# A change to a kernel

A Trainium2 kernel in Tile for eight cores. Each change is traced through the code before it is run; then its result is given, and at the end why.

## The kernel

This version passes the check below.

~~~python
import numpy as np
import concourse.bass as bass
from concourse import mybir
from concourse.libnrt import PhysicalAddress, get_dma_mask_from_physical, logical_to_physical_core_id
from concourse.masks import make_identity
F32 = mybir.dt.float32
BF16 = mybir.dt.bfloat16
FP16 = mybir.dt.float16
I32 = mybir.dt.int32
I16 = mybir.dt.int16
ALU = mybir.AluOpType
ACT = mybir.ActivationFunctionType
AX = mybir.AxisListType
NG = 16
NE = 8
Y_LIM = 4.5
X_LIM = 5.5
def input_shard_spec():
    return {"x": (("core_a", "core_b"), None, None, None)}
def _tables():
    p = np.arange(128)
    c4, r = (p % 64) % 4, p // 64
    k = np.arange(9)
    base = np.zeros((128, 2, 9), np.float32)
    base[:, 0, :] = (r - 0.5)[:, None] + (k // 3 - 1)[None, :]
    base[:, 1, :] = (c4 - 1.5)[:, None] + (k % 3 - 1)[None, :]
    wc = np.zeros((128, 2), np.float32)
    wc[:, 0] = (p % 40) // 4 - 4.5
    wc[:, 1] = 4 * (p // 40) + p % 4 - 5.5
    msk = np.ones((2, 128, 20), np.float32)
    msk[0, :, 0:2] = 0.0
    msk[1, :, 18:20] = 0.0
    org = np.zeros((2, 128, 2, 16), np.float32)
    for hh in range(2):
        org[hh, :, 0, :] = 32 * hh + 2 * np.arange(16)[None, :]
        org[hh, :, 1, :] = (4 * ((p % 64) // 4))[:, None]
    return base, wc, msk, org
def kernel(tc, ins, outs):
    nc = tc.nc
    V, S, T, G, SP = nc.vector, nc.scalar, nc.tensor, nc.gpsimd, nc.sync
    x, out = ins["x"], outs[0]
    pid = nc.partition_id()
    h = pid % 2
    base_np, wc_np, msk_np, org_np = _tables()
    base_d = nc.inline_tensor(base_np, name="t_base")
    wc_d = nc.inline_tensor(wc_np, name="t_wc")
    msk_d = nc.inline_tensor(msk_np, name="t_msk")
    org_d = nc.inline_tensor(org_np, name="t_org")
    from contextlib import ExitStack
    with ExitStack() as st:
        cp = st.enter_context(tc.tile_pool(name="const", bufs=1))
        sp = st.enter_context(tc.tile_pool(name="small", bufs=2))
        dp = st.enter_context(tc.tile_pool(name="dram", bufs=1, space=bass.MemoryType.DRAM))
        pp = st.enter_context(tc.tile_pool(name="psum", bufs=1, space=bass.MemoryType.PSUM))
        wp = st.enter_context(tc.tile_pool(name="work", bufs=2))
        xpad = dp.tile([18, 40, 4, 256], BF16, name="xpad")
        co = dp.tile([NG, 3, 128, 9], FP16, name="co")
        cbd = dp.tile([4, NE * 512], BF16, name="cbd")
        xfull = dp.tile([4096, 256], BF16, name="xfull")
        X = cp.tile([128, 20, 256], BF16, name="X")
        xf = x[0]
        def rows(r0, n):
            return xf[bass.ds(r0, n), :, :].rearrange("(i r) c d -> (r c) i d", r=2)
        SP.dma_start(out=X[:, 0:2, :], in_=rows(28 * h, 4))
        SP.dma_start(out=X[:, 2:6, :], in_=rows(32 * h, 8))
        SP.dma_start(out=X[:, 6:10, :], in_=rows(32 * h + 8, 8))
        SP.dma_start(out=X[:, 10:14, :], in_=rows(32 * h + 16, 8))
        SP.dma_start(out=X[:, 14:18, :], in_=rows(32 * h + 24, 8))
        SP.dma_start(out=X[:, 18:20, :], in_=rows(28 * h + 32, 4))
        msk = cp.tile([128, 20], F32, name="msk")
        S.dma_start(out=msk[:], in_=msk_d[bass.ds(h, 1), :, :].rearrange("o p i -> (o p) i"))
        Wof = cp.tile([128, 18, 27], BF16, name="Wof")
        S.dma_start(out=Wof[:], in_=ins["L0_conv_offset_kernel"].rearrange("a b (h p) f -> p (a b h) f", p=128))
        ob = cp.tile([1, 27], BF16, name="ob")
        S.dma_start(out=ob[:], in_=ins["L0_conv_offset_bias"].rearrange("(o f) -> o f", o=1))
        base = cp.tile([128, 2, 9], F32, name="base")
        S.dma_start(out=base[:], in_=base_d[:, :, :])
        wcs = cp.tile([128, 2], F32, name="wcs")
        S.dma_start(out=wcs[:], in_=wc_d[:, :])
        nwc = cp.tile([128, 2], F32, name="nwc")
        G.tensor_scalar(nwc[:], wcs[:], -1.0, None, ALU.mult)
        ident = cp.tile([128, 128], BF16, name="ident")
        make_identity(nc, ident[:])
        ones = cp.tile([1, 128], BF16, name="ones")
        V.memset(ones[:], 1.0)
        onec = cp.tile([128, 1], BF16, name="onec")
        V.memset(onec[:], 1.0)
        zer = cp.tile([40, 4 * 256], BF16, name="zer")
        V.memset(zer[:], 0.0)
        G.dma_start(out=xpad[0].rearrange("r c d -> r (c d)"), in_=zer[:])
        G.dma_start(out=xpad[17].rearrange("r c d -> r (c d)"), in_=zer[:])
        Wc = cp.tile([128, 18, 256], BF16, name="Wc")
        G.dma_start(out=Wc[:], in_=ins["L0_conv_kernel"].rearrange("a b (h p) f -> p (a b h) f", p=128))
        cb_ = cp.tile([1, 256], BF16, name="cb_")
        G.dma_start(out=cb_[:], in_=ins["L0_conv_bias"].rearrange("(o f) -> o f", o=1))
        b1r = cp.tile([16, 128], BF16, name="b1r")
        G.dma_start(out=b1r[:], in_=ins["L0_ffn_b1"].rearrange("e (h p) -> (e h) p", p=128))
        b2 = cp.tile([8, 256], BF16, name="b2")
        G.dma_start(out=b2[:], in_=ins["L0_ffn_b2"][:, :])
        rwr = cp.tile([8, 256], BF16, name="rwr")
        G.dma_start(out=rwr[:], in_=ins["L0_ffn_router_w"][:, :])
        w1 = cp.tile([128, NE, 2, 256], BF16, name="w1")
        w2 = cp.tile([128, NE, 2, 256], BF16, name="w2")
        b1 = cp.tile([128, 16], F32, name="b1")
        rw = cp.tile([128, 2, 8], BF16, name="rw")
        mhalf = cp.tile([128, 8], F32, name="mhalf")
        V.memset(mhalf[:], -0.5)
        def rsqrt(var, n, eps, y):
            ve = sp.tile([128, n], F32, name=f"ve{n}")
            G.tensor_scalar(ve[:], var, eps, None, ALU.add)
            G.tensor_tensor(y, ve[:], mhalf[:, 0:n], ALU.pow)
        def layer_norm_tiles(src, dst, n, eps, mask):
            mv = sp.tile([128, n, 2], F32, name=f"mv{n}")
            for i in range(n):
                bs = sp.tile([128, 6], F32, name="bs")
                V.bn_stats(bs[:], src[:, i, :])
                V.bn_aggr(mv[:, i, :], bs[:])
            rstd = sp.tile([128, n], F32, name=f"rstd{n}")
            rsqrt(mv[:, :, 1], n, eps, rstd[:])
            if mask is not None:
                G.tensor_tensor(rstd[:], rstd[:], mask, ALU.mult)
            nm = sp.tile([128, n], F32, name=f"nm{n}")
            G.tensor_tensor(nm[:], mv[:, :, 0], rstd[:], ALU.mult)
            G.tensor_scalar(nm[:], nm[:], -1.0, None, ALU.mult)
            for i in range(n):
                S.activation(dst[:, i, :], src[:, i, :], ACT.Identity, bias=nm[:, i:i + 1], scale=rstd[:, i:i + 1])
        p1 = tc.tile_pool(name="p1", bufs=1)
        p1s = p1.__enter__()
        xnT = p1s.tile([128, 3, 2, 36, 64], BF16, name="xnT")
        G.memset(xnT[:, 0, :, :, 0:1], 0.0)
        G.memset(xnT[:, 2, :, :, 63:64], 0.0)
        cot = cp.tile([128, NG, 3, 9], FP16, name="cot")
        far = cp.tile([128, 4, 2], F32, name="far")
        def phase_a(ch, t0, t1, g0, g1):
            n = t1 - t0
            xn = p1s.tile([128, n, 256], BF16, name="xn", tag="xn", bufs=2)
            layer_norm_tiles(X[:, t0:t1, :], xn, n, 1e-6, msk[:, t0:t1])
            for i in range(n):
                for r in range(2):
                    (SP if r else G).dma_start(
                        out=xpad[1:17, 2 * (t0 + i) + r].rearrange("q c d -> q (c d)"),
                        in_=xn[64 * r:64 * r + 64, i, :])
            tiles = [i for i in range(t0, t1) if 1 <= i <= 18]
            nt = len(tiles)
            ro = 2 * tiles[0] - 2
            for hh in range(2):
                pt = pp.tile([128, nt, 128], BF16, name="pt", tag="cv", bufs=2)
                for m, i in enumerate(tiles):
                    T.transpose(pt[:, m, :], xn[:, i - t0, 128 * hh:128 * hh + 128], ident[:])
                S.copy(xnT[:, 1, hh, ro:ro + 2 * nt, :], pt[:].rearrange("p n (r c) -> p (n r) c", r=2))
                src = xnT[:, 1, hh, ro:ro + 2 * nt, :]
                V.tensor_copy(xnT[:, 0, hh, ro:ro + 2 * nt, 1:64], src[:, :, 0:63])
                V.tensor_copy(xnT[:, 2, hh, ro:ro + 2 * nt, 0:63], src[:, :, 1:64])
            m = g1 - g0
            po = pp.tile([128, m, 27], F32, name="po", tag="ph2", bufs=2)
            for g in range(g0, g1):
                T.matmul(po[:, g - g0, :], lhsT=ones[:], rhs=ob[:], start=True, stop=False)
                n = 0
                for k in range(9):
                    for hh in range(2):
                        n += 1
                        r0 = 2 * g + k // 3 + 1
                        T.matmul(po[:, g - g0, :], lhsT=xnT[:, k % 3, hh, r0:r0 + 2, :], rhs=Wof[:, 2 * k + hh, :],
                                 start=False, stop=(n == 18))
            V.tensor_tensor(cot[:, g0:g1, 0:2, :], po[:, :, 0:18].rearrange("p g (k a) -> p g a k", a=2),
                            base[:].rearrange("p (o a) k -> p o a k", o=1).broadcast_to([128, m, 2, 9]), ALU.add)
            th = sp.tile([128, m, 9], F32, name=f"th{m}")
            S.activation(th[:], po[:, :, 18:27], ACT.Tanh, scale=0.5)
            V.tensor_scalar(cot[:, g0:g1, 2, :], th[:], 0.5, 0.5, ALU.mult, ALU.add)
            SP.dma_start(out=co[g0:g1].rearrange("g a p k -> p (g a) k"), in_=cot[:, g0:g1].rearrange("p g a k -> p (g a) k"))
            ab = sp.tile([128, m, 2, 9], FP16, name=f"ab{m}")
            V.tensor_scalar(ab[:].bitcast(I16), cot[:, g0:g1, 0:2, :].bitcast(I16), 0x7FFF, None, ALU.bitwise_and)
            V.tensor_reduce(far[:, ch, :], ab[:].rearrange("p g a k -> p a g k"), axis=AX.XY, op=ALU.max)
        Ss, wins = {}, {}
        def prep(g):
            win = wp.tile([120, 16, 256], BF16, name="win", bufs=3)
            for d in range(3):
                SP.dma_start(out=win[40 * d:40 * d + 40],
                             in_=xpad[d:d + 16, 2 * g:2 * g + 10].rearrange("q r c d -> (r c) q d"))
            cob = wp.tile([128, 3, 1152], FP16, name="cob", bufs=3)
            SP.dma_start(out=cob[:].rearrange("p a t -> p (a t)"), in_=bass.AP(co.tensor, co[g].offset, [[0, 128], [1, 3456]]))
            V.tensor_scalar(cob[:, 0], cob[:, 0, :], wcs[:, 0:1], None, ALU.subtract)
            V.tensor_scalar(cob[:, 0].bitcast(I16), cob[:, 0].bitcast(I16), 0x7FFF, None, ALU.bitwise_and)
            V.tensor_scalar(cob[:, 0], cob[:, 0], 1.0, 1.0, ALU.min, ALU.subtract)
            S.activation(cob[:, 1], cob[:, 1], ACT.Abs, bias=nwc[:, 1:2])
            V.tensor_scalar(cob[:, 1], cob[:, 1], 1.0, 1.0, ALU.min, ALU.subtract)
            V.tensor_tensor(cob[:, 1], cob[:, 1], cob[:, 0], ALU.mult)
            V.tensor_tensor(cob[:, 1], cob[:, 1], cob[:, 2], ALU.mult)
            Ss[g], wins[g] = cob[:, 1].rearrange("p (r j c k) -> p r j c k", r=2, j=16, c=4), win
        bils = {}
        def hats(g):
            win, Sv = wins[g], Ss[g]
            bil = wp.tile([128, 2, 9, 128], BF16, name="bil")
            j0 = 0
            for nj in (6, 5, 5):
                for hh in range(2):
                    ph = pp.tile([128, 512], F32, name="ph", bufs=3)
                    ov = ph[:, 0:72 * nj].rearrange("p (k r j c) -> p r j c k", k=9, r=2, j=nj)
                    for jj in range(nj):
                        T.matmul(ov[:, :, jj], lhsT=win[:, j0 + jj, 128 * hh:128 * hh + 128],
                                 rhs=Sv[0:120, :, j0 + jj], start=True, stop=True)
                    bo = bil[:, hh].rearrange("p k (r q) -> p (k r) q", r=2)[:, :, 4 * j0:4 * (j0 + nj)]
                    src = ph[:, 0:72 * nj].rearrange("p (k q) -> p k q", q=4 * nj)
                    if hh == 1 and nj == 5:
                        V.tensor_copy(bo, src)
                    else:
                        S.copy(bo, src)
                j0 += nj
            bils[g] = bil
        def far_samples():
            with tc.tile_pool(name="slow", bufs=1) as fp, tc.tile_pool(name="slow2", bufs=2) as f2:
                org = fp.tile([128, 2, 16], F32, name="org")
                SP.dma_start(out=org[:], in_=org_d[bass.ds(h, 1)].rearrange("o p a g -> (o p) a g"))
                with tc.For_i(0, 16, 1) as it:
                    xi = f2.tile([128, 2, 256], BF16, name="xi")
                    SP.dma_start(out=xi[:], in_=xf[bass.ds(it * 4, 4), :, :].rearrange("(i r) c d -> (r c) i d", r=2))
                    xo = f2.tile([128, 2, 256], BF16, name="xo")
                    layer_norm_tiles(xi, xo, 2, 1e-6, None)
                    SP.dma_start(out=xfull[bass.ds(it * 256, 256), :].rearrange("(i p) d -> p i d", p=128), in_=xo[:])
                shp = [128, 16, 9]
                ft = lambda nm: fp.tile(shp, F32, name=nm)
                W, inw, pos = [[None] * 2, [None] * 2], [[None] * 2, [None] * 2], [[None] * 2, [None] * 2]
                for a, (sh, lo, hi) in enumerate(((0.5, -4.0, 5.0), (1.5, -4.0, 7.0))):
                    u, f0, tmp = ft(f"u{a}"), ft(f"f{a}"), ft(f"tmp{a}")
                    V.tensor_scalar(u[:], cot[:, :, a, :], 100.0, -100.0, ALU.min, ALU.max)
                    V.tensor_scalar(u[:], u[:], sh, None, ALU.add)
                    V.tensor_scalar(f0[:], u[:], -0.5, None, ALU.add)
                    V.tensor_scalar(f0[:], f0[:], 12582912.0, None, ALU.add)
                    V.tensor_scalar(f0[:], f0[:], -12582912.0, None, ALU.add)
                    for c in range(2):
                        if c:
                            V.tensor_scalar(f0[:], f0[:], 1.0, None, ALU.add)
                        w, iw, ps = ft(f"w{a}{c}"), ft(f"iw{a}{c}"), ft(f"ps{a}{c}")
                        V.tensor_tensor(w[:], u[:], f0[:], ALU.subtract)
                        V.tensor_scalar(tmp[:], w[:], -1.0, None, ALU.mult)
                        V.tensor_tensor(w[:], w[:], tmp[:], ALU.max)
                        V.tensor_scalar(w[:], w[:], -1.0, 1.0, ALU.mult, ALU.add)
                        V.tensor_scalar(w[:], w[:], 0.0, None, ALU.max)
                        V.tensor_scalar(iw[:], f0[:], lo, None, ALU.is_ge)
                        V.tensor_scalar(tmp[:], f0[:], hi, None, ALU.is_le)
                        V.tensor_tensor(iw[:], iw[:], tmp[:], ALU.mult)
                        V.tensor_tensor(ps[:], f0[:], org[:, a, :].rearrange("p (g o) -> p g o", o=1).broadcast_to(shp), ALU.add)
                        V.tensor_scalar(tmp[:], ps[:], 0.0, None, ALU.is_ge)
                        V.tensor_tensor(w[:], w[:], tmp[:], ALU.mult)
                        V.tensor_scalar(tmp[:], ps[:], 63.0, None, ALU.is_le)
                        V.tensor_tensor(w[:], w[:], tmp[:], ALU.mult)
                        V.tensor_scalar(ps[:], ps[:], 0.0, 63.0, ALU.max, ALU.min)
                        W[a][c], inw[a][c], pos[a][c] = w, iw, ps
                wt = fp.tile([128, 16, 36], F32, name="wt")
                ix = fp.tile([128, 16, 36], I32, name="ix")
                tq = ft("tq")
                for cy in range(2):
                    for cx in range(2):
                        sl = slice(9 * (2 * cy + cx), 9 * (2 * cy + cx) + 9)
                        V.tensor_tensor(tq[:], inw[0][cy][:], inw[1][cx][:], ALU.mult)
                        V.tensor_scalar(tq[:], tq[:], -1.0, 1.0, ALU.mult, ALU.add)
                        V.tensor_tensor(tq[:], tq[:], W[0][cy][:], ALU.mult)
                        V.tensor_tensor(tq[:], tq[:], W[1][cx][:], ALU.mult)
                        V.tensor_tensor(wt[:, :, sl], tq[:], cot[:, :, 2, :], ALU.mult)
                        V.scalar_tensor_tensor(tq[:], pos[0][cy][:], 64.0, pos[1][cx][:], ALU.mult, ALU.add)
                        V.tensor_copy(ix[:, :, sl], tq[:])
                with tc.For_i(0, 16, 1) as it:
                    wg = f2.tile([128, 36], F32, name="wg")
                    V.tensor_copy(wg[:], wt[:, bass.ds(it, 1), :].rearrange("p o q -> p (o q)"))
                    ig = f2.tile([128, 36], I32, name="ig")
                    V.tensor_copy(ig[:], ix[:, bass.ds(it, 1), :].rearrange("p o q -> p (o q)"))
                    pc = pp.tile([128, 256], F32, name="pcs", tag="y")
                    for k in range(9):
                        acc = None
                        for c in range(4):
                            q = 9 * c + k
                            gt = f2.tile([128, 256], BF16, name="gt")
                            G.indirect_dma_start(out=gt[:], out_offset=None, in_=xfull[:, :],
                                                 in_offset=bass.IndirectOffsetOnAxis(ap=ig[:, q:q + 1], axis=0))
                            na = f2.tile([128, 256], F32 if c < 3 else BF16, name="ac" if c < 3 else "acb")
                            if c == 0:
                                V.tensor_scalar(na[:], gt[:], wg[:, q:q + 1], None, ALU.mult)
                            else:
                                V.scalar_tensor_tensor(na[:], gt[:], wg[:, q:q + 1], acc[:], ALU.mult, ALU.add)
                            acc = na
                        ptf = pp.tile([128, 2, 128], BF16, name="ptf", tag="cv", bufs=2)
                        for hh in range(2):
                            T.transpose(ptf[:, hh, :], acc[:, 128 * hh:128 * hh + 128], ident[:])
                        sm = f2.tile([128, 2, 128], BF16, name="sm")
                        V.tensor_copy(sm[:], ptf[:])
                        for hh in range(2):
                            T.matmul(pc[:], lhsT=sm[:, hh, :], rhs=Wc[:, 2 * k + hh, :],
                                     start=(k == 0 and hh == 0), stop=(k == 8 and hh == 1))
                    xg = X[:, bass.ds(it + 2, 1), :].rearrange("p o d -> p (o d)")
                    V.tensor_tensor(xg, xg, pc[:], ALU.add)
        phase_a(0, 0, 6, 0, 3)
        G.dma_start(out=w1[:].rearrange("p e h f -> p (e h) f"), in_=ins["L0_ffn_w1"].rearrange("e (h p) f -> p (e h) f", p=128))
        G.dma_start(out=w2[:].rearrange("p e h f -> p (e h) f"), in_=ins["L0_ffn_w2"].rearrange("e (h p) f -> p (e h) f", p=128))
        phase_a(1, 6, 10, 3, 7)
        prep(0)
        phase_a(2, 10, 14, 7, 11)
        prep(1)
        phase_a(3, 14, 20, 11, 16)
        fm = sp.tile([128, 2], F32, name="fm")
        V.tensor_reduce(fm[:], far[:].rearrange("p c a -> p a c"), axis=AX.X, op=ALU.max)
        fy = sp.tile([128, 1], F32, name="fy")
        V.tensor_scalar(fy[:], fm[:, 0:1], X_LIM - Y_LIM, None, ALU.add)
        fb = sp.tile([128, 1], BF16, name="fb")
        V.tensor_tensor(fy[:], fy[:], fm[:, 1:2], ALU.max)
        V.tensor_scalar(fb[:], fy[:], X_LIM, None, ALU.is_gt)
        pf = pp.tile([1, 1], F32, name="pf", tag="y")
        T.matmul(pf[:], lhsT=onec[:], rhs=fb[:], start=True, stop=True)
        fi = sp.tile([1, 1], I32, name="fi")
        V.tensor_copy(fi[:], pf[:])
        flag = nc.values_load(fi[0:1, 0:1], min_val=0, max_val=128)
        pt = pp.tile([128, 3, 16], BF16, name="ptb", tag="cv", bufs=2)
        T.transpose(pt[:, 0, 0:16], b1r[:], ident[0:16, 0:16])
        T.transpose(pt[:, 1, 0:8], rwr[:, 0:128], ident[0:8, 0:8])
        T.transpose(pt[:, 2, 0:8], rwr[:, 128:256], ident[0:8, 0:8])
        V.tensor_copy(b1[:], pt[:, 0, :])
        V.tensor_copy(rw[:], pt[:, 1:3, 0:8])
        p1.__exit__(None, None, None)
        hats(0)
        hats(1)
        with tc.If(flag > 0):
            far_samples()
        mp = st.enter_context(tc.tile_pool(name="moe", bufs=2))
        O = [cp.tile([128, 4, 256], BF16, name=f"O{b}") for b in range(4)]
        EV = dp.tile([NG * 8, 128, 256], BF16, name="EV")
        state = {}
        def conv_ln(g):
            b, gb = g // 4, g % 4
            if gb == 0:
                state[b] = dict(
                    tokT=mp.tile([128, 2, 512], BF16, name="tokT"),
                    lg=sp.tile([128, 4, 8], F32, name="lg"),
                    basef=mp.tile([128, 4, 256], F32, name="basef"))
            s = state[b]
            bil = bils[g]
            pc = pp.tile([128, 256], F32, name="pc", tag="cv", bufs=2)
            T.matmul(pc[:], lhsT=ones[:], rhs=cb_[:], start=True, stop=False)
            for k in range(9):
                for hh in range(2):
                    T.matmul(pc[:], lhsT=bil[:, hh, k, :], rhs=Wc[:, 2 * k + hh, :], start=False, stop=(k == 8 and hh == 1))
            t = wp.tile([128, 256], F32, name="t")
            V.tensor_tensor(t[:], pc[:], X[:, g + 2, :], ALU.add)
            bs = sp.tile([128, 6], F32, name="bs2")
            mv = sp.tile([128, 2], F32, name="mv2")
            V.bn_stats(bs[:], t[:])
            V.bn_aggr(mv[:], bs[:])
            rstd = sp.tile([128, 1], F32, name="rstd2")
            rsqrt(mv[:, 1:2], 1, 1e-5, rstd[:])
            tok = wp.tile([128, 256], BF16, name="tok")
            V.tensor_scalar(tok[:], t[:], mv[:, 0:1], rstd[:], ALU.subtract, ALU.mult)
            G.tensor_tensor(s["basef"][:, gb, :], t[:], tok[:], ALU.add)
            pt = pp.tile([128, 2, 128], BF16, name="pt2", tag="cv", bufs=2)
            for hh in range(2):
                T.transpose(pt[:, hh, :], tok[:, 128 * hh:128 * hh + 128], ident[:])
            S.copy(s["tokT"][:, :, 128 * gb:128 * gb + 128], pt[:])
            pl = pp.tile([128, 8], F32, name="pl", tag="cv", bufs=2)
            for hh in range(2):
                T.matmul(pl[:], lhsT=s["tokT"][:, hh, 128 * gb:128 * gb + 128], rhs=rw[:, hh, :], start=(hh == 0), stop=(hh == 1))
            V.tensor_copy(s["lg"][:, gb, :], pl[:])
        def router(b):
            s = state[b]
            lg = s["lg"]
            m8 = sp.tile([128, 4, 8], F32, name="m8")
            for i in range(4):
                V.max(m8[:, i, :], lg[:, i, :])
            d = sp.tile([128, 4, 8], F32, name="d")
            bc = lambda ap: ap.broadcast_to([128, 4, 8])
            V.tensor_tensor(d[:], lg[:], bc(m8[:, :, 0:1]), ALU.subtract)
            th = sp.tile([128, 4, 8], F32, name="th2")
            S.activation(th[:], d[:], ACT.Tanh, scale=0.5)
            den = sp.tile([128, 4, 8], F32, name="den")
            V.tensor_scalar(den[:], th[:], -1.0, 1.0, ALU.mult, ALU.add)
            V.reciprocal(den[:], den[:])
            V.scalar_tensor_tensor(d[:], th[:], 1.0, den[:], ALU.add, ALU.mult)
            z = sp.tile([128, 4, 1], F32, name="z")
            V.tensor_reduce(z[:, :, 0], d[:], axis=AX.X, op=ALU.add)
            V.reciprocal(z[:], z[:])
            V.tensor_tensor(d[:], d[:], bc(z[:]), ALU.mult)
            mk = sp.tile([128, 4, 8], F32, name="mk")
            V.tensor_tensor(mk[:], lg[:], bc(m8[:, :, 1:2]), ALU.is_ge)
            V.tensor_tensor(d[:], d[:], mk[:], ALU.mult)
            V.tensor_reduce(z[:, :, 0], d[:], axis=AX.X, op=ALU.add)
            V.tensor_scalar(z[:], z[:], 1e-12, None, ALU.max)
            V.reciprocal(z[:], z[:])
            comb = sp.tile([128, 4, 8], BF16, name="comb")
            V.tensor_tensor(comb[:], d[:], bc(z[:]), ALU.mult)
            pt = pp.tile([8, 4, 128], BF16, name="pt3", tag="cv", bufs=2)
            for i in range(4):
                T.transpose(pt[:, i, :], comb[:, i, :], ident[:])
            combT = sp.tile([8, 512], BF16, name="combT")
            V.tensor_copy(combT[:], pt[:].rearrange("p a b -> p (a b)"))
            SP.dma_start(out=cbd[b].rearrange("(e t) -> e t", e=8), in_=combT[:])
            CB = mp.tile([128, NE, 512], BF16, name="CB", bufs=2)
            SP.dma_start(out=CB[:].rearrange("p e t -> p (e t)"), in_=bass.AP(cbd.tensor, cbd[b].offset, [[0, 128], [1, NE * 512]]))
            s["CB"], s["combT"] = CB, combT
        def moe(b):
            s = state[b]
            HS = []
            for e in range(NE):
                hs = mp.tile([128, 2, 512], BF16, name=f"HS{e}", bufs=1)
                HS.append(hs)
                for hh in range(2):
                    ph2 = pp.tile([128, 512], F32, name="ph2", bufs=2)
                    for dd in range(2):
                        T.matmul(ph2[:], lhsT=w1[:, e, dd, 128 * hh:128 * hh + 128], rhs=s["tokT"][:, dd, :], start=(dd == 0), stop=(dd == 1))
                    hg = wp.tile([128, 512], BF16, name="hg", bufs=3)
                    S.activation(hg[:], ph2[:], ACT.Gelu, bias=b1[:, 2 * e + hh:2 * e + hh + 1])
                    V.tensor_tensor(hs[:, hh, :], hg[:], s["CB"][:, e, :], ALU.mult)
            for i in range(4):
                py = pp.tile([128, 256], F32, name="py", tag="y")
                T.matmul(py[:], lhsT=s["combT"][:, 128 * i:128 * i + 128], rhs=b2[:], start=True, stop=False)
                for e in range(NE):
                    for hh in range(2):
                        T.matmul(py[:], lhsT=HS[e][:, hh, 128 * i:128 * i + 128], rhs=w2[:, e, hh, :], start=False, stop=(e == 7 and hh == 1))
                V.tensor_tensor(O[b][:, i, :], py[:], s["basef"][:, i, :], ALU.add)
        of = out.rearrange("a b c d -> (a b c d)").rearrange("(g p d) -> g p d", p=128, d=256)
        r0 = pid == 0
        pieces = [(0, 0, 4), (1, 0, 4), (2, 0, 4), (3, 0, 2), (3, 2, 4)]
        with tc.collective(replica_groups=[list(range(8))], shared_outs=[EV[:]], sems=len(pieces)) as cc:
            def send(n):
                b, i0, i1 = pieces[n]
                SP.dma_start(out=of[4 * b + i0:4 * b + i1].rearrange("g p d -> p g d"), in_=O[b][:, i0:i1, :], cond=r0)
                for arm in tc.SwitchCoreId([mybir.EngineType.Pool], n=128):
                    rank = arm.logical % 8
                    if rank == 0:
                        if n == 0:
                            cc.wait_entry_barrier(synchronizes=[EV[:]])
                        cc.wait_inc(cc.sems[n], 3 * 16 + 4 * 8, acquire=[EV[:]])
                        continue
                    dst = logical_to_physical_core_id(arm.logical - rank, arm.node_id_4)
                    pa = PhysicalAddress.from_phys(dst, node_id=arm.node_id_4)
                    g = 16 * rank + 4 * b
                    cc.remote_dma(EV[g + i0:g + i1].rearrange("g p d -> p g d"), O[b][:, i0:i1, :],
                                  remote_sem=cc.sems[n], pid=pa.pnc, routing_id=pa.rid,
                                  dma_engine_mask=get_dma_mask_from_physical(int(arm) % 128, dst))
            def collect(n):
                b, i0, i1 = pieces[n]
                sl = lambda t: t.rearrange("(r g) p d -> r g p d", r=8)[1:8, 4 * b + i0:4 * b + i1].rearrange("r g p d -> r (g p d)")
                SP.dma_start(out=sl(of), in_=sl(EV[:]), cond=r0)
            for g in range(NG):
                if g + 2 < NG:
                    prep(g + 2)
                if g > 1:
                    hats(g)
                conv_ln(g)
                if g % 4 == 3:
                    router(g // 4)
                if g in (5, 9):
                    moe(g // 4 - 1)
                    send(g // 4 - 1)
            moe(2)
            send(2)
            moe(3)
            send(3)
            send(4)
            for n in range(5):
                collect(n)
~~~

## The check

Each version is built for the chip and then run in the instruction-level simulator with its race detector on. The run must end, and the outputs must be finite and agree with the reference within bounds. A version can fail by a data race, a semaphore race, a deadlock, NaN or inf, wrong values, a read of memory that it has not written, or a refusal by the build. The simulator fills memory that was never written with NaN and refuses most reads of bytes that still belong to an earlier tile. Tile gives a tile its slot at its first write; tiles of one tag take their slots in the order in which the code first writes them, while other ready work may be reordered; a deadlock over slots is found when the kernel is built.

## Change 1, to the kernel above

~~~diff
--- before.py
+++ after.py
@@ -77,8 +77,14 @@
         S.dma_start(out=base[:], in_=base_d[:, :, :])
         wcs = cp.tile([128, 2], F32, name="wcs")
         S.dma_start(out=wcs[:], in_=wc_d[:, :])
-        nwc = cp.tile([128, 2], F32, name="nwc")
-        G.tensor_scalar(nwc[:], wcs[:], -1.0, None, ALU.mult)
+        cb_ = cp.tile([1, 256], BF16, name="cb_")
+        S.dma_start(out=cb_[:], in_=ins["L0_conv_bias"].rearrange("(o f) -> o f", o=1))
+        b1r = cp.tile([16, 128], BF16, name="b1r")
+        S.dma_start(out=b1r[:], in_=ins["L0_ffn_b1"].rearrange("e (h p) -> (e h) p", p=128))
+        b2 = cp.tile([8, 256], BF16, name="b2")
+        S.dma_start(out=b2[:], in_=ins["L0_ffn_b2"][:, :])
+        rwr = cp.tile([8, 256], BF16, name="rwr")
+        S.dma_start(out=rwr[:], in_=ins["L0_ffn_router_w"][:, :])
         ident = cp.tile([128, 128], BF16, name="ident")
         make_identity(nc, ident[:])
         ones = cp.tile([1, 128], BF16, name="ones")
@@ -89,26 +95,29 @@
         V.memset(zer[:], 0.0)
         G.dma_start(out=xpad[0].rearrange("r c d -> r (c d)"), in_=zer[:])
         G.dma_start(out=xpad[17].rearrange("r c d -> r (c d)"), in_=zer[:])
+        nwc = cp.tile([128, 2], F32, name="nwc")
         Wc = cp.tile([128, 18, 256], BF16, name="Wc")
-        G.dma_start(out=Wc[:], in_=ins["L0_conv_kernel"].rearrange("a b (h p) f -> p (a b h) f", p=128))
-        cb_ = cp.tile([1, 256], BF16, name="cb_")
-        G.dma_start(out=cb_[:], in_=ins["L0_conv_bias"].rearrange("(o f) -> o f", o=1))
-        b1r = cp.tile([16, 128], BF16, name="b1r")
-        G.dma_start(out=b1r[:], in_=ins["L0_ffn_b1"].rearrange("e (h p) -> (e h) p", p=128))
-        b2 = cp.tile([8, 256], BF16, name="b2")
-        G.dma_start(out=b2[:], in_=ins["L0_ffn_b2"][:, :])
-        rwr = cp.tile([8, 256], BF16, name="rwr")
-        G.dma_start(out=rwr[:], in_=ins["L0_ffn_router_w"][:, :])
         w1 = cp.tile([128, NE, 2, 256], BF16, name="w1")
         w2 = cp.tile([128, NE, 2, 256], BF16, name="w2")
         b1 = cp.tile([128, 16], F32, name="b1")
         rw = cp.tile([128, 2, 8], BF16, name="rw")
         mhalf = cp.tile([128, 8], F32, name="mhalf")
         V.memset(mhalf[:], -0.5)
-        def rsqrt(var, n, eps, y):
+        def rsqrt_pool(var, n, eps, y):
             ve = sp.tile([128, n], F32, name=f"ve{n}")
             G.tensor_scalar(ve[:], var, eps, None, ALU.add)
             G.tensor_tensor(y, ve[:], mhalf[:, 0:n], ALU.pow)
+        def rsqrt(var, n, eps, y):
+            ve = sp.tile([128, n], F32, name=f"rs_ve{n}")
+            V.tensor_scalar(ve[:], var, eps, None, ALU.add)
+            ii = sp.tile([128, n], I32, name=f"rs_i{n}")
+            V.tensor_scalar(ii[:], ve[:].bitcast(I32), 1, None, ALU.logical_shift_right)
+            V.tensor_scalar(y.bitcast(I32), ii[:], -1.0, float(0x5F3759DF), ALU.mult, ALU.add)
+            t = sp.tile([128, n], F32, name=f"rs_t{n}")
+            for _ in range(3):
+                V.tensor_tensor(t[:], y, y, ALU.mult)
+                V.scalar_tensor_tensor(t[:], t[:], -0.5, ve[:], ALU.mult, ALU.mult)
+                V.scalar_tensor_tensor(y, t[:], 1.5, y, ALU.add, ALU.mult)
         def layer_norm_tiles(src, dst, n, eps, mask):
             mv = sp.tile([128, n, 2], F32, name=f"mv{n}")
             for i in range(n):
@@ -118,12 +127,9 @@
             rstd = sp.tile([128, n], F32, name=f"rstd{n}")
             rsqrt(mv[:, :, 1], n, eps, rstd[:])
             if mask is not None:
-                G.tensor_tensor(rstd[:], rstd[:], mask, ALU.mult)
-            nm = sp.tile([128, n], F32, name=f"nm{n}")
-            G.tensor_tensor(nm[:], mv[:, :, 0], rstd[:], ALU.mult)
-            G.tensor_scalar(nm[:], nm[:], -1.0, None, ALU.mult)
+                V.tensor_tensor(rstd[:], rstd[:], mask, ALU.mult)
             for i in range(n):
-                S.activation(dst[:, i, :], src[:, i, :], ACT.Identity, bias=nm[:, i:i + 1], scale=rstd[:, i:i + 1])
+                V.tensor_scalar(dst[:, i, :], src[:, i, :], mv[:, i, 0:1], rstd[:, i:i + 1], ALU.subtract, ALU.mult)
         p1 = tc.tile_pool(name="p1", bufs=1)
         p1s = p1.__enter__()
         xnT = p1s.tile([128, 3, 2, 36, 64], BF16, name="xnT")
@@ -131,28 +137,39 @@
         G.memset(xnT[:, 2, :, :, 63:64], 0.0)
         cot = cp.tile([128, NG, 3, 9], FP16, name="cot")
         far = cp.tile([128, 4, 2], F32, name="far")
-        def phase_a(ch, t0, t1, g0, g1):
+        xns, pos = {}, {}
+        TS = [(0, 5), (5, 10), (10, 15), (15, 20)]
+        GS = [(0, 2), (2, 7), (7, 12), (12, 16)]
+        def a_ln(ch):
+            t0, t1 = TS[ch]
             n = t1 - t0
-            xn = p1s.tile([128, n, 256], BF16, name="xn", tag="xn", bufs=2)
+            xn = xns[ch] = p1s.tile([128, n, 256], BF16, name="xn", tag="xn", bufs=2)
             layer_norm_tiles(X[:, t0:t1, :], xn, n, 1e-6, msk[:, t0:t1])
             for i in range(n):
                 for r in range(2):
-                    (SP if r else G).dma_start(
+                    (G if r else SP).dma_start(
                         out=xpad[1:17, 2 * (t0 + i) + r].rearrange("q c d -> q (c d)"),
                         in_=xn[64 * r:64 * r + 64, i, :])
-            tiles = [i for i in range(t0, t1) if 1 <= i <= 18]
-            nt = len(tiles)
-            ro = 2 * tiles[0] - 2
+        def a_rows(ch):
+            tiles = [i for i in range(*TS[ch]) if 1 <= i <= 18]
+            return tiles, 2 * tiles[0] - 2, 2 * tiles[-1]
+        def a_tp(ch):
+            xn = xns[ch]
+            tiles, ro, re = a_rows(ch)
             for hh in range(2):
-                pt = pp.tile([128, nt, 128], BF16, name="pt", tag="cv", bufs=2)
+                pt = pp.tile([128, len(tiles), 128], BF16, name="pt", tag="cv", bufs=2)
                 for m, i in enumerate(tiles):
-                    T.transpose(pt[:, m, :], xn[:, i - t0, 128 * hh:128 * hh + 128], ident[:])
-                S.copy(xnT[:, 1, hh, ro:ro + 2 * nt, :], pt[:].rearrange("p n (r c) -> p (n r) c", r=2))
-                src = xnT[:, 1, hh, ro:ro + 2 * nt, :]
-                V.tensor_copy(xnT[:, 0, hh, ro:ro + 2 * nt, 1:64], src[:, :, 0:63])
-                V.tensor_copy(xnT[:, 2, hh, ro:ro + 2 * nt, 0:63], src[:, :, 1:64])
-            m = g1 - g0
-            po = pp.tile([128, m, 27], F32, name="po", tag="ph2", bufs=2)
+                    T.transpose(pt[:, m, :], xn[:, i - TS[ch][0], 128 * hh:128 * hh + 128], ident[:])
+                S.copy(xnT[:, 1, hh, ro:re, :], pt[:].rearrange("p n (r c) -> p (n r) c", r=2))
+        def a_sh(ch):
+            _, ro, re = a_rows(ch)
+            for hh in range(2):
+                src = xnT[:, 1, hh, ro:re, :]
+                V.tensor_copy(xnT[:, 0, hh, ro:re, 1:64], src[:, :, 0:63])
+                V.tensor_copy(xnT[:, 2, hh, ro:re, 0:63], src[:, :, 1:64])
+        def a_off(ch):
+            g0, g1 = GS[ch]
+            po = pos[ch] = pp.tile([128, g1 - g0, 27], F32, name="po", tag="ph2", bufs=2)
             for g in range(g0, g1):
                 T.matmul(po[:, g - g0, :], lhsT=ones[:], rhs=ob[:], start=True, stop=False)
                 n = 0
@@ -162,35 +179,42 @@
                         r0 = 2 * g + k // 3 + 1
                         T.matmul(po[:, g - g0, :], lhsT=xnT[:, k % 3, hh, r0:r0 + 2, :], rhs=Wof[:, 2 * k + hh, :],
                                  start=False, stop=(n == 18))
+        def a_co(ch):
+            g0, g1 = GS[ch]
+            m, po = g1 - g0, pos[ch]
+            th = sp.tile([128, m, 9], F32, name=f"th{m}")
+            S.activation(th[:], po[:, :, 18:27], ACT.Tanh, scale=0.5)
             V.tensor_tensor(cot[:, g0:g1, 0:2, :], po[:, :, 0:18].rearrange("p g (k a) -> p g a k", a=2),
                             base[:].rearrange("p (o a) k -> p o a k", o=1).broadcast_to([128, m, 2, 9]), ALU.add)
-            th = sp.tile([128, m, 9], F32, name=f"th{m}")
-            S.activation(th[:], po[:, :, 18:27], ACT.Tanh, scale=0.5)
             V.tensor_scalar(cot[:, g0:g1, 2, :], th[:], 0.5, 0.5, ALU.mult, ALU.add)
             SP.dma_start(out=co[g0:g1].rearrange("g a p k -> p (g a) k"), in_=cot[:, g0:g1].rearrange("p g a k -> p (g a) k"))
             ab = sp.tile([128, m, 2, 9], FP16, name=f"ab{m}")
             V.tensor_scalar(ab[:].bitcast(I16), cot[:, g0:g1, 0:2, :].bitcast(I16), 0x7FFF, None, ALU.bitwise_and)
             V.tensor_reduce(far[:, ch, :], ab[:].rearrange("p g a k -> p a g k"), axis=AX.XY, op=ALU.max)
-        Ss, wins = {}, {}
-        def prep(g):
-            win = wp.tile([120, 16, 256], BF16, name="win", bufs=3)
+        Ss, wins, cobs = {}, {}, {}
+        def fetch(g):
+            win = wins[g] = wp.tile([120, 16, 256], BF16, name="win", bufs=3)
             for d in range(3):
                 SP.dma_start(out=win[40 * d:40 * d + 40],
                              in_=xpad[d:d + 16, 2 * g:2 * g + 10].rearrange("q r c d -> (r c) q d"))
-            cob = wp.tile([128, 3, 1152], FP16, name="cob", bufs=3)
+            cob = cobs[g] = wp.tile([128, 3, 1152], FP16, name="cob", bufs=4)
             SP.dma_start(out=cob[:].rearrange("p a t -> p (a t)"), in_=bass.AP(co.tensor, co[g].offset, [[0, 128], [1, 3456]]))
+        def weights(g):
+            cob = cobs[g]
+            S.activation(cob[:, 1], cob[:, 1], ACT.Abs, bias=nwc[:, 1:2])
             V.tensor_scalar(cob[:, 0], cob[:, 0, :], wcs[:, 0:1], None, ALU.subtract)
             V.tensor_scalar(cob[:, 0].bitcast(I16), cob[:, 0].bitcast(I16), 0x7FFF, None, ALU.bitwise_and)
             V.tensor_scalar(cob[:, 0], cob[:, 0], 1.0, 1.0, ALU.min, ALU.subtract)
-            S.activation(cob[:, 1], cob[:, 1], ACT.Abs, bias=nwc[:, 1:2])
+            G.tensor_tensor(cob[:, 0], cob[:, 0], cob[:, 2], ALU.mult)
             V.tensor_scalar(cob[:, 1], cob[:, 1], 1.0, 1.0, ALU.min, ALU.subtract)
+        def weights2(g):
+            cob = cobs[g]
             V.tensor_tensor(cob[:, 1], cob[:, 1], cob[:, 0], ALU.mult)
-            V.tensor_tensor(cob[:, 1], cob[:, 1], cob[:, 2], ALU.mult)
-            Ss[g], wins[g] = cob[:, 1].rearrange("p (r j c k) -> p r j c k", r=2, j=16, c=4), win
+            Ss[g] = cob[:, 1].rearrange("p (r j c k) -> p r j c k", r=2, j=16, c=4)
         bils = {}
-        def hats(g):
+        def hats(g, fill=lambda: None):
             win, Sv = wins[g], Ss[g]
-            bil = wp.tile([128, 2, 9, 128], BF16, name="bil")
+            bil = bils[g] = wp.tile([128, 2, 9, 128], BF16, name="bil", bufs=3)
             j0 = 0
             for nj in (6, 5, 5):
                 for hh in range(2):
@@ -201,12 +225,13 @@
                                  rhs=Sv[0:120, :, j0 + jj], start=True, stop=True)
                     bo = bil[:, hh].rearrange("p k (r q) -> p (k r) q", r=2)[:, :, 4 * j0:4 * (j0 + nj)]
                     src = ph[:, 0:72 * nj].rearrange("p (k q) -> p k q", q=4 * nj)
-                    if hh == 1 and nj == 5:
+                    if hh == 1:
                         V.tensor_copy(bo, src)
                     else:
                         S.copy(bo, src)
+                    if hh == 1 and j0 < 11:
+                        fill()
                 j0 += nj
-            bils[g] = bil
         def far_samples():
             with tc.tile_pool(name="slow", bufs=1) as fp, tc.tile_pool(name="slow2", bufs=2) as f2:
                 org = fp.tile([128, 2, 16], F32, name="org")
@@ -288,14 +313,38 @@
                                      start=(k == 0 and hh == 0), stop=(k == 8 and hh == 1))
                     xg = X[:, bass.ds(it + 2, 1), :].rearrange("p o d -> p (o d)")
                     V.tensor_tensor(xg, xg, pc[:], ALU.add)
-        phase_a(0, 0, 6, 0, 3)
-        G.dma_start(out=w1[:].rearrange("p e h f -> p (e h) f"), in_=ins["L0_ffn_w1"].rearrange("e (h p) f -> p (e h) f", p=128))
-        G.dma_start(out=w2[:].rearrange("p e h f -> p (e h) f"), in_=ins["L0_ffn_w2"].rearrange("e (h p) f -> p (e h) f", p=128))
-        phase_a(1, 6, 10, 3, 7)
-        prep(0)
-        phase_a(2, 10, 14, 7, 11)
-        prep(1)
-        phase_a(3, 14, 20, 11, 16)
+        ms = st.enter_context(tc.manual_schedule())
+        for k in range(3):
+            SP.dma_start(out=Wc[:, 6 * k:6 * k + 6, :], in_=ins["L0_conv_kernel"][k].rearrange("b (h p) f -> p (b h) f", p=128))
+        a_ln(0)
+        a_tp(0)
+        a_ln(1)
+        a_sh(0)
+        a_tp(1)
+        a_off(0)
+        a_ln(2)
+        a_co(0)
+        fetch(0)
+        a_sh(1)
+        a_tp(2)
+        a_off(1)
+        G.tensor_scalar(nwc[:], wcs[:], -1.0, None, ALU.mult)
+        a_ln(3)
+        a_co(1)
+        fetch(1)
+        a_sh(2)
+        a_tp(3)
+        a_off(2)
+        weights(0)
+        a_co(2)
+        weights2(0)
+        a_sh(3)
+        a_off(3)
+        fetch(2)
+        SP.dma_start(out=w1[:].rearrange("p e h f -> p (e h) f"), in_=ins["L0_ffn_w1"].rearrange("e (h p) f -> p (e h) f", p=128))
+        SP.dma_start(out=w2[:].rearrange("p e h f -> p (e h) f"), in_=ins["L0_ffn_w2"].rearrange("e (h p) f -> p (e h) f", p=128))
+        weights(1)
+        a_co(3)
         fm = sp.tile([128, 2], F32, name="fm")
         V.tensor_reduce(fm[:], far[:].rearrange("p c a -> p a c"), axis=AX.X, op=ALU.max)
         fy = sp.tile([128, 1], F32, name="fy")
@@ -303,11 +352,12 @@
         fb = sp.tile([128, 1], BF16, name="fb")
         V.tensor_tensor(fy[:], fy[:], fm[:, 1:2], ALU.max)
         V.tensor_scalar(fb[:], fy[:], X_LIM, None, ALU.is_gt)
+        weights2(1)
+        hats(0)
         pf = pp.tile([1, 1], F32, name="pf", tag="y")
         T.matmul(pf[:], lhsT=onec[:], rhs=fb[:], start=True, stop=True)
         fi = sp.tile([1, 1], I32, name="fi")
         V.tensor_copy(fi[:], pf[:])
-        flag = nc.values_load(fi[0:1, 0:1], min_val=0, max_val=128)
         pt = pp.tile([128, 3, 16], BF16, name="ptb", tag="cv", bufs=2)
         T.transpose(pt[:, 0, 0:16], b1r[:], ident[0:16, 0:16])
         T.transpose(pt[:, 1, 0:8], rwr[:, 0:128], ident[0:8, 0:8])
@@ -315,28 +365,29 @@
         V.tensor_copy(b1[:], pt[:, 0, :])
         V.tensor_copy(rw[:], pt[:, 1:3, 0:8])
         p1.__exit__(None, None, None)
-        hats(0)
-        hats(1)
+        flag = nc.values_load(fi[0:1, 0:1], min_val=0, max_val=128)
         with tc.If(flag > 0):
             far_samples()
         mp = st.enter_context(tc.tile_pool(name="moe", bufs=2))
         O = [cp.tile([128, 4, 256], BF16, name=f"O{b}") for b in range(4)]
         EV = dp.tile([NG * 8, 128, 256], BF16, name="EV")
-        state = {}
-        def conv_ln(g):
-            b, gb = g // 4, g % 4
-            if gb == 0:
+        state, toks = {}, {}
+        def conv(g):
+            b = g // 4
+            if g % 4 == 0:
                 state[b] = dict(
-                    tokT=mp.tile([128, 2, 512], BF16, name="tokT"),
+                    tokT=mp.tile([128, 2, 512], BF16, name="tokT", bufs=3),
                     lg=sp.tile([128, 4, 8], F32, name="lg"),
-                    basef=mp.tile([128, 4, 256], F32, name="basef"))
-            s = state[b]
+                    basef=mp.tile([128, 4, 256], F32, name="basef", bufs=3))
             bil = bils[g]
             pc = pp.tile([128, 256], F32, name="pc", tag="cv", bufs=2)
             T.matmul(pc[:], lhsT=ones[:], rhs=cb_[:], start=True, stop=False)
             for k in range(9):
                 for hh in range(2):
                     T.matmul(pc[:], lhsT=bil[:, hh, k, :], rhs=Wc[:, 2 * k + hh, :], start=False, stop=(k == 8 and hh == 1))
+            return pc
+        def ln2(g, pc):
+            s = state[g // 4]
             t = wp.tile([128, 256], F32, name="t")
             V.tensor_tensor(t[:], pc[:], X[:, g + 2, :], ALU.add)
             bs = sp.tile([128, 6], F32, name="bs2")
@@ -344,14 +395,20 @@
             V.bn_stats(bs[:], t[:])
             V.bn_aggr(mv[:], bs[:])
             rstd = sp.tile([128, 1], F32, name="rstd2")
-            rsqrt(mv[:, 1:2], 1, 1e-5, rstd[:])
-            tok = wp.tile([128, 256], BF16, name="tok")
+            rsqrt_pool(mv[:, 1:2], 1, 1e-5, rstd[:])
+            return t, mv, rstd
+        def ln2b(g, t, mv, rstd):
+            tok = toks[g] = wp.tile([128, 256], BF16, name="tok")
             V.tensor_scalar(tok[:], t[:], mv[:, 0:1], rstd[:], ALU.subtract, ALU.mult)
-            G.tensor_tensor(s["basef"][:, gb, :], t[:], tok[:], ALU.add)
+            G.tensor_tensor(state[g // 4]["basef"][:, g % 4, :], t[:], tok[:], ALU.add)
+        def tr(g):
+            s, gb, tok = state[g // 4], g % 4, toks[g]
             pt = pp.tile([128, 2, 128], BF16, name="pt2", tag="cv", bufs=2)
             for hh in range(2):
                 T.transpose(pt[:, hh, :], tok[:, 128 * hh:128 * hh + 128], ident[:])
             S.copy(s["tokT"][:, :, 128 * gb:128 * gb + 128], pt[:])
+        def logits(g):
+            s, gb = state[g // 4], g % 4
             pl = pp.tile([128, 8], F32, name="pl", tag="cv", bufs=2)
             for hh in range(2):
                 T.matmul(pl[:], lhsT=s["tokT"][:, hh, 128 * gb:128 * gb + 128], rhs=rw[:, hh, :], start=(hh == 0), stop=(hh == 1))
@@ -405,6 +462,7 @@
                     hg = wp.tile([128, 512], BF16, name="hg", bufs=3)
                     S.activation(hg[:], ph2[:], ACT.Gelu, bias=b1[:, 2 * e + hh:2 * e + hh + 1])
                     V.tensor_tensor(hs[:, hh, :], hg[:], s["CB"][:, e, :], ALU.mult)
+                    yield
             for i in range(4):
                 py = pp.tile([128, 256], F32, name="py", tag="y")
                 T.matmul(py[:], lhsT=s["combT"][:, 128 * i:128 * i + 128], rhs=b2[:], start=True, stop=False)
@@ -412,6 +470,7 @@
                     for hh in range(2):
                         T.matmul(py[:], lhsT=HS[e][:, hh, 128 * i:128 * i + 128], rhs=w2[:, e, hh, :], start=False, stop=(e == 7 and hh == 1))
                 V.tensor_tensor(O[b][:, i, :], py[:], s["basef"][:, i, :], ALU.add)
+                yield
         of = out.rearrange("a b c d -> (a b c d)").rearrange("(g p d) -> g p d", p=128, d=256)
         r0 = pid == 0
         pieces = [(0, 0, 4), (1, 0, 4), (2, 0, 4), (3, 0, 2), (3, 2, 4)]
@@ -436,21 +495,57 @@
                 b, i0, i1 = pieces[n]
                 sl = lambda t: t.rearrange("(r g) p d -> r g p d", r=8)[1:8, 4 * b + i0:4 * b + i1].rearrange("r g p d -> r (g p d)")
                 SP.dma_start(out=sl(of), in_=sl(EV[:]), cond=r0)
-            for g in range(NG):
-                if g + 2 < NG:
-                    prep(g + 2)
-                if g > 1:
-                    hats(g)
-                conv_ln(g)
-                if g % 4 == 3:
-                    router(g // 4)
-                if g in (5, 9):
-                    moe(g // 4 - 1)
-                    send(g // 4 - 1)
-            moe(2)
+            gens = []
+            def fill():
+                while gens:
+                    try:
+                        next(gens[0])
+                        return
+                    except StopIteration:
+                        gens.pop(0)
+            sends = {0: 10, 1: 14}
+            collects = {0: 13}
+            for g in range(-1, NG + 1):
+                if 0 <= g + 3 < NG and g + 3 > 2:
+                    fetch(g + 3)
+                if 1 < g + 2 < NG:
+                    weights(g + 2)
+                    weights2(g + 2)
+                if g in (6, 10, 14):
+                    gens.append(moe((g - 6) // 4))
+                if 0 < g + 1 < NG:
+                    hats(g + 1, fill)
+                if 0 <= g - 1 < NG:
+                    tr(g - 1)
+                fill()
+                if 0 <= g < NG:
+                    pc = conv(g)
+                    s = ln2(g, pc)
+                if 0 <= g - 1 < NG:
+                    logits(g - 1)
+                    if (g - 1) % 4 == 3:
+                        router((g - 1) // 4)
+                fill()
+                if 0 <= g < NG:
+                    ln2b(g, *s)
+                for n in sends:
+                    if sends[n] == g:
+                        send(n)
+                for n in collects:
+                    if collects[n] == g:
+                        collect(n)
+                fill()
+            while gens:
+                fill()
             send(2)
-            moe(3)
+            gens.append(moe(3))
+            for _ in range(18):
+                fill()
+            collect(1)
             send(3)
+            while gens:
+                fill()
             send(4)
-            for n in range(5):
-                collect(n)
+            collect(2)
+            collect(3)
+            collect(4)
~~~

### Trace

1. Hunks in order.
- Small loads `cb_`, `b1r`, `b2`, `rwr` move from G to S. The `nwc` compute moves later. `Wc` becomes three SP loads.
- `rsqrt` becomes a bit-trick on V, and the old form is kept as `rsqrt_pool`. The normalisation apply moves from S to V.
- `phase_a` splits into `a_ln`, `a_tp`, `a_sh`, `a_off`, `a_co` with new `TS`, `GS`.
- `prep` splits into `fetch`, `weights`, `weights2`. `cob` has bufs 4 and `bil` bufs 3. `hats` takes `fill`.
- `tc.manual_schedule()` fixes the order, and `w1`, `w2` load on SP.
- `conv_ln` splits. `tokT` and `basef` have bufs 3. `moe` becomes a generator. The main loop is skewed, and some collects come early.

2. Moved loads. Does HWDGE cast? The Trainium skill's DMA page ties a cast to GpSimd. The unchanged lines load `X` (SP), `Wof` and `ob` (S) into BF16 tiles, so those inputs are already bf16. The dtypes of the moved weights are not printed. A mix is possible but unlikely. For `Wc`, `ins[...][k]` rearranged `b (h p) f -> p (b h) f` gives index 2b+h, and offset 6k makes 2(3k+b)+h. That matches `Wc[:, 2 * k + hh, :]` in `conv`.

3. `rsqrt`. `ve` = var + eps is positive. The shift by 1 runs int32 to int32. Then `ii * -1.0 + 0x5F3759DF` goes through fp32, whose rounding at about 1e9 is some tens of units in the bit pattern, negligible for a seed. Each trip computes t = y·y, t = -0.5·t·ve, y = (t+1.5)·y, which is the Newton step; a 3% seed error falls to rounding after three. `ii` is written before its read, and `y.bitcast(I32)` fills y before `y, y`. The two pointer scalars `mv[:, i, 0:1]` and `rstd[:, i:i + 1]` are both F32, as the shared dtype rule requires. A masked column gives (x-mean)·0 = 0.

4. Row coverage. `a_rows`: chunk 0 has tiles 1..4, rows 0..8 exclusive; chunk 1 rows 8..18; chunk 2 rows 18..28; chunk 3 tiles 15..18, rows 28..36. Group g reads rows 2g+1 to 2g+4. Group 1 ends at row 6, group 6 at 16, group 11 at 26, group 15 at 34. Each `a_off(ch)` comes after `a_sh(ch)`, so all rows and shifted copies exist. The edge columns keep their memsets.

5. DRAM order. `fetch(0)` needs xpad columns 0..9, tiles 0..4, written by `a_ln(0)`, and `co[0]` from `a_co(0)`; both precede it. `fetch(1)` needs tile 5 from `a_ln(1)` and `co[1]`. `fetch(2)` needs tile 6 and `co[2]` from `a_co(1)`, called earlier. `fetch(3)` onward follow `a_co(3)`. `nwc` is computed before `weights(0)`. `weights` multiplies `cob[:, 0]` by `cob[:, 2]` on Pool, all in SBUF; `weights2` multiplies by `cob[:, 1]`. It is the same product in another order.

6. Slots under fixed order: is any old tile still used after its successor's first write?
- `xn` (2): `a_ln(2)` follows `a_tp(0)`, and `a_ln(3)` follows `a_tp(1)`.
- `po` (2): `a_off(2)` follows `a_co(0)`, and `a_off(3)` follows `a_co(1)`.
- `win` (3): `fetch(3)` at g=0 follows `hats(0)`; `fetch(4)` at g=1 follows `hats(1)` at g=0. In general `fetch(g+3)` follows `hats(g)` of the trip before. `fetch(15)` at g=12 follows `hats(12)` at g=11.
- `cob` (4) has one slot more, and `bil` (3) holds at most two live.
- `cv` (2): in a trip the order is pt2, copy, pc, add, pl, copy, pt3, copy; each is consumed before two more follow.

7. Does the name `th{m}` with m=2 clash with the router's `name="th2"`? Both are `sp` F32 tiles, [128,2,9] and [128,4,8]. A tag's slot is sized to the larger, and the first user is finished long before g=4. It is only sharing.

8. Fill counts. `hats` calls `fill` for j0 = 0 and 6 (11 fails `j0 < 11`), giving 2; the body adds 3, so 5 per trip. `moe` yields 16+4 = 20 times. `moe(0)` enters at g=6 before `hats(7)` and reaches its 20th yield in the last fill of g=9. At g=10 the first fill exhausts it and steps `moe(1)`, which finishes at g=13. `moe(2)` gets 5 at g=14, 3 at g=15, 3 at g=16, then the drain. `send(0)` at g=10 and `send(1)` at g=14 thus find `O` full. For `moe(3)`, 18 steps are 16 plus i=0,1, which covers piece (3,0,2) for `send(3)`; `send(4)` follows the drain.

9. Tiles across those generators. `tokT` and `basef` (3): block 3 starts at g=12, `moe(0)` ended at g=9. `CB` and `combT` (2): `router(2)` at g=12 needs block 0 done at g=9; `router(3)` at g=16 needs block 1 done at g=13. `HS` (1): `moe(1)` writes HS0 after all `py` of `moe(0)`. Inputs: `router(0)` runs at g=4 and `tr(3)` at g=4, before g=6; `router(3)` at g=16 precedes `moe(3)`. `tok` (2): `tr(g-1)` comes before `ln2b(g)`. `t`, `mv2`, `rstd2` are consumed in the same trip.

10. The If and space. `fi` follows `a_co(3)`, and `far_samples` runs after the `p1` exit and before the first `conv`, so X is updated before `ln2`. Its `pos` is local, so the outer dict is not touched. PSUM: cv 2, ph 3, ph2 2, y 1 makes 8 banks, unchanged; `pt` is 5·256 = 1280 bytes. SBUF: about 51 KiB of constants, 71 KiB of `work`, 50 KiB of `moe`, plus a few of `small`, makes under 185 of about 208 KiB.

11. Early collects. Could `collect(0)` at g=13 read before data lands? Rank 0 runs `cc.wait_inc(cc.sems[0], ..., acquire=[EV[:]])` at g=10, and the read of EV depends on that acquire. Later remote writes hit pieces 1 to 4, other g slices of EV, so they do not overlap. `collect(1)` follows `send(1)`; `collect(2)`, `(3)` and `(4)` follow their sends. Each piece has its own semaphore, with counts unchanged. Rank 0's Pool stalls at g=10, but senders need only the entry barrier, which rank 0 passes there first. No cycle of cores forms.

12. Weighing: no fault was found. The riskiest new access is the early EV read in `collect(0)` while later pieces arrive, closed by `wait_inc(cc.sems[n], ...)` and the disjoint slices; next come the slots held by the generators, closed by the 5-per-trip count. What remains open is the unprinted dtype of moved inputs and the behaviour of `manual_schedule`. The forecast is a pass.

Verdict before the run: it passes the check (chance of passing: 80 in 100).

### Result

The version passed the check.

## Why change 1 passed

A near version deadlocked:

~~~text
concourse.bass_interp.DeadlockException: Deadlock detected!
Tile basef_2345 (needed by I-2423, InstTensorTensor from kernel.py::402) is waiting for a slot of tag 'basef' (without tag= or offset=, a tile's tag is its name) of pool 'moe' (bufs=2); all of that tag's slots are held by basef_1431, basef_1826.
Tile win_2612 (needed by I-2613, InstDMACopy from kernel.py::198) is waiting for a slot of tag 'win' (without tag= or offset=, a tile's tag is its name) of pool 'work' (bufs=3); all of that tag's slots are held by win_2117, win_2274, win_2431.
If the tiles on a line above must be live at the same time, raise bufs= for their tag or give some of them another tag.
[cut]
~~~

From that version to this one:

~~~diff
--- before.py
+++ after.py
@@ -230,5 +230,6 @@
                     else:
                         S.copy(bo, src)
-                    fill()
+                    if hh == 1 and j0 < 11:
+                        fill()
                 j0 += nj
         def far_samples():
@@ -376,7 +377,7 @@
             if g % 4 == 0:
                 state[b] = dict(
-                    tokT=mp.tile([128, 2, 512], BF16, name="tokT"),
+                    tokT=mp.tile([128, 2, 512], BF16, name="tokT", bufs=3),
                     lg=sp.tile([128, 4, 8], F32, name="lg"),
-                    basef=mp.tile([128, 4, 256], F32, name="basef"))
+                    basef=mp.tile([128, 4, 256], F32, name="basef", bufs=3))
             bil = bils[g]
             pc = pp.tile([128, 256], F32, name="pc", tag="cv", bufs=2)
@@ -514,5 +515,5 @@
                     gens.append(moe((g - 6) // 4))
                 if 0 < g + 1 < NG:
-                    hats(g + 1, fill if g % 2 else (lambda: None))
+                    hats(g + 1, fill)
                 if 0 <= g - 1 < NG:
                     tr(g - 1)
~~~

Tightest spot: `basef` of block 2. `ln2b(8)` writes it first in trip g=8, while blocks 0 and 1 still hold theirs. The only last reader of block 0's tile is `V.tensor_tensor(O[b][:, i, :], py[:], s["basef"][:, i, :], ALU.add)` in `moe(0)`, which comes in steps 17 to 20 of its 20. In this version `moe(0)` enters at g=6 and gets 5 fills a trip, so 5+5+2+2 = 14 steps precede `ln2b(8)`. The release stands later in the manual order than the write that needs it. Vector reaches it only after `weights2(11)` in trip 9, which reads the `cob[:, 0]` that Pool multiplies in `weights(11)`, queued behind the waiting `basef` write. So two slots cannot do; `bufs=3` on `basef` closes it. Block 3 then needs block 0's slot at g=12, and `moe(0)` ends its 20 steps at g=9.

The near version had two slots. Its pacing (6 hat fills on odd g, none on even, plus 3) also gives 3+9+2 = 14, so it met the same wait. The message names a `basef` tile needed by an `InstTensorTensor`, with both slots held; those are likely blocks 2, 0 and 1. The `win` line is likely a consequence. By count, the pacing edits alone would not have cured it (not run). `tokT` would not have needed the third slot: step 16 is reached before `tr(8)` in trip 9.

The rule, slots freed only after their tile's last use in a fixed order, comes from the code with the message.

On a chip. No chip run of this version is shown, and a pass in the simulator leaves that open.

The trace in hindsight. The forecast was right. Step 9 decided it with "block 3 starts at g=12, `moe(0)` ended at g=9", resting on step 8's 5 fills a trip, which recount correctly. It did not ask what two slots would have done at g=8. Step 11 is false in "Rank 0's Pool stalls at g=10": `cc.wait_inc` by default executes nothing and holds no engine; later accesses of `EV`, such as `collect(0)` on SP, wait for the count. That does not change its conclusion. Step 2 rested on unprinted weight dtypes, and step 12 left `manual_schedule` open; the pass settles both for this build and simulator only.

To carry over. When a consumer is spread as a generator over later trips of a hand-ordered loop, count its steps up to the next first write of each tag it reads, and compare the tiles live then with `bufs`.
